# A change to a kernel

A Trainium2 kernel in Tile for eight cores. Each change is traced through the code before it is run; then its result is given, and at the end why.

## The reference

~~~python
import numpy as np
import jax
import jax.numpy as jnp
def _softmax(x, axis=-1):
    return jax.nn.softmax(x, axis=axis)
def _gelu(x):
    return jax.nn.gelu(x, approximate=True)
def _silu(x):
    return jax.nn.silu(x)
def _sigmoid(x):
    return jax.nn.sigmoid(x)
def _layernorm(x, axis=-1, eps=1e-05):
    m = jnp.mean(x, axis=axis, keepdims=True)
    v = jnp.var(x, axis=axis, keepdims=True)
    return (x - m) / jnp.sqrt(v + eps)
def _scatter_add(tgt, idx, src, axis=0):
    return tgt.at[idx].add(src)
def _segment_sum(src, seg, n):
    return jax.ops.segment_sum(src, seg, n)
kernel_name = 'mk_macaron_d1_jaxref_r4_f051a0'
def setup_float32(seed: int=0):
    np.random.seed(seed)
    _w = jnp.asarray
    def _L0_attn_setup():
        import jax, jax.numpy as jnp
        import numpy as np
        B, T, D = (2, 512, 512)
        QH, KVH = (16, 4)
        HD = D // QH
        def rotate_half(x):
            d = x.shape[-1] // 2
            return jnp.concatenate([-x[..., d:], x[..., :d]], axis=-1)
        def rope_tables(head_dim, seq_len, theta=10000.0):
            freqs = 1.0 / theta ** (jnp.arange(0, head_dim, 2, dtype=jnp.float32) / head_dim)
            t = jnp.arange(seq_len, dtype=jnp.float32)
            ang = t[:, None] * freqs[None, :]
            cos = jnp.tile(jnp.cos(ang), (1, 2))
            sin = jnp.tile(jnp.sin(ang), (1, 2))
            return (cos, sin)
        def apply_rope(x, cos, sin):
            c = cos[None, None, :, :]
            s = sin[None, None, :, :]
            return x * c + rotate_half(x) * s
        key = jax.random.key(0)
        kx, kq, kk, kv, ko = jax.random.split(key, 5)
        scale = D ** (-0.5)
        return {'x': jax.random.normal(kx, (B, T, D), dtype=jnp.float32), 'wq': jax.random.normal(kq, (D, D), dtype=jnp.float32) * scale, 'wk': jax.random.normal(kk, (D, KVH * HD), dtype=jnp.float32) * scale, 'wv': jax.random.normal(kv, (D, KVH * HD), dtype=jnp.float32) * scale, 'wo': jax.random.normal(ko, (D, D), dtype=jnp.float32) * scale}
    _L0_attn_in = _L0_attn_setup()
    def _L0_ffn_setup():
        import jax, jax.numpy as jnp
        import numpy as np
        N_EXPERTS = 8
        TOP_K = 2
        D_MODEL = 512
        D_FF = 256
        BATCH, SEQ = (2, 512)
        def _trunc_normal(key, shape, fan_in):
            std = jnp.sqrt(1.0 / 3.0) / jnp.sqrt(float(fan_in))
            return jax.random.truncated_normal(key, -2.0, 2.0, shape, dtype=jnp.float32) * std
        key = jax.random.key(0)
        kx, kr, k1, k2, k3 = jax.random.split(key, 5)
        x = jax.random.normal(kx, (BATCH, SEQ, D_MODEL), dtype=jnp.float32)
        router_w = jax.random.uniform(kr, (N_EXPERTS, D_MODEL), dtype=jnp.float32, minval=-1.0, maxval=1.0) / jnp.sqrt(float(D_MODEL))
        w1 = _trunc_normal(k1, (N_EXPERTS, D_MODEL, D_FF), D_MODEL)
        w2 = _trunc_normal(k2, (N_EXPERTS, D_MODEL, D_FF), D_MODEL)
        w3 = _trunc_normal(k3, (N_EXPERTS, D_FF, D_MODEL), D_FF)
        return {'x': x, 'router_w': router_w, 'w1': w1, 'w2': w2, 'w3': w3}
    _L0_ffn_in = _L0_ffn_setup()
    _d = {'L0_attn_x': _L0_attn_in['x'], 'L0_attn_wq': _L0_attn_in['wq'], 'L0_attn_wk': _L0_attn_in['wk'], 'L0_attn_wv': _L0_attn_in['wv'], 'L0_attn_wo': _L0_attn_in['wo'], 'L0_ffn_router_w': _L0_ffn_in['router_w'], 'L0_ffn_w1': _L0_ffn_in['w1'], 'L0_ffn_w2': _L0_ffn_in['w2'], 'L0_ffn_w3': _L0_ffn_in['w3']}
    _x0 = _d['L0_attn_x']
    _d['L0_attn_x'] = jax.random.normal(jax.random.fold_in(jax.random.key(0), 1), (1, 2048, 512), dtype=_x0.dtype)
    del _x0
    return _d
def reference_float32(L0_attn_x, L0_attn_wq, L0_attn_wk, L0_attn_wv, L0_attn_wo, L0_ffn_router_w, L0_ffn_w1, L0_ffn_w2, L0_ffn_w3):
    def _L0_attn_ref(x, wq, wk, wv, wo):
        import jax, jax.numpy as jnp
        import numpy as np
        B, T, D = (2, 512, 512)
        QH, KVH = (16, 4)
        HD = D // QH
        def rotate_half(x):
            d = x.shape[-1] // 2
            return jnp.concatenate([-x[..., d:], x[..., :d]], axis=-1)
        def rope_tables(head_dim, seq_len, theta=10000.0):
            freqs = 1.0 / theta ** (jnp.arange(0, head_dim, 2, dtype=jnp.float32) / head_dim)
            t = jnp.arange(seq_len, dtype=jnp.float32)
            ang = t[:, None] * freqs[None, :]
            cos = jnp.tile(jnp.cos(ang), (1, 2))
            sin = jnp.tile(jnp.sin(ang), (1, 2))
            return (cos, sin)
        def apply_rope(x, cos, sin):
            c = cos[None, None, :, :]
            s = sin[None, None, :, :]
            return x * c + rotate_half(x) * s
        b, t, d = x.shape
        cos, sin = rope_tables(HD, t)
        q = (x @ wq).reshape(b, t, QH, HD).transpose(0, 2, 1, 3)
        k = (x @ wk).reshape(b, t, KVH, HD).transpose(0, 2, 1, 3)
        v = (x @ wv).reshape(b, t, KVH, HD).transpose(0, 2, 1, 3)
        q = apply_rope(q, cos, sin)
        k = apply_rope(k, cos, sin)
        g = QH // KVH
        k = jnp.repeat(k, g, axis=1)
        v = jnp.repeat(v, g, axis=1)
        attn = jnp.einsum('bhqd,bhkd->bhqk', q, k) / np.sqrt(HD)
        mask = jnp.triu(jnp.ones((t, t), dtype=bool), k=1)
        attn = jnp.where(mask[None, None], -jnp.inf, attn)
        attn = jax.nn.softmax(attn, axis=-1)
        out = jnp.einsum('bhqk,bhkd->bhqd', attn, v)
        out = out.transpose(0, 2, 1, 3).reshape(b, t, d)
        return out @ wo
    def _L0_ffn_ref(x, router_w, w1, w2, w3):
        import jax, jax.numpy as jnp
        import numpy as np
        N_EXPERTS = 8
        TOP_K = 2
        D_MODEL = 512
        D_FF = 256
        BATCH, SEQ = (2, 512)
        def _trunc_normal(key, shape, fan_in):
            std = jnp.sqrt(1.0 / 3.0) / jnp.sqrt(float(fan_in))
            return jax.random.truncated_normal(key, -2.0, 2.0, shape, dtype=jnp.float32) * std
        B, S, D = x.shape
        xf = x.reshape(-1, D)
        n_tokens = xf.shape[0]
        logits = xf @ router_w.T
        topk_vals, topk_idx = jax.lax.top_k(logits, TOP_K)
        topk_weights = jax.nn.softmax(topk_vals, axis=-1)
        gate = jax.nn.silu(jnp.einsum('nd,edf->enf', xf, w1))
        value = jnp.einsum('nd,edf->enf', xf, w2)
        expert_out = jnp.einsum('enf,efd->end', gate * value, w3)
        tok = jnp.arange(n_tokens)[:, None]
        selected = expert_out[topk_idx, tok]
        out = jnp.sum(selected * topk_weights[..., None], axis=1)
        return out.reshape(B, S, D)
    x = L0_attn_x
    x = x + 0.5 * _L0_ffn_ref(_layernorm(x, axis=-1), L0_ffn_router_w, L0_ffn_w1, L0_ffn_w2, L0_ffn_w3)
    x = x + _L0_attn_ref(_layernorm(x, axis=-1), L0_attn_wq, L0_attn_wk, L0_attn_wv, L0_attn_wo)
    x = x + 0.5 * _L0_ffn_ref(_layernorm(x, axis=-1), L0_ffn_router_w, L0_ffn_w1, L0_ffn_w2, L0_ffn_w3)
    return x
_drawn_inputs = setup_float32
def setup_float32(seed=0):
    import zlib
    import numpy as np
    out = dict(_drawn_inputs(seed))
    spreads = {}
    factors = {}
    for name, (base, spread) in spreads.items():
        noise = np.random.default_rng([zlib.crc32(name.encode()), seed]).standard_normal(out[name].shape)
        drawn = base * np.exp(spread * noise) if base else spread * noise
        out[name] = jnp.asarray(drawn.astype(out[name].dtype))
    for name, factor in factors.items():
        out[name] = (out[name] * factor).astype(out[name].dtype)
    return out
def setup_inputs():
    return {k: jnp.asarray(v).astype(jnp.bfloat16) for k, v in setup_float32(0).items()}
def reference(**inputs):
    out = reference_float32(**{k: v.astype(jnp.float32) for k, v in inputs.items()})
    return jax.tree.map(lambda v: v.astype(jnp.bfloat16), out)
~~~

## The kernel

This version passes the check below.

~~~python
import math
import ml_dtypes
import numpy as np
from concourse import bass, mybir
F = mybir.dt.float32
B = mybir.dt.bfloat16
AF = mybir.ActivationFunctionType
AL = mybir.AluOpType
ENG = mybir.EngineType
T, D, QH, KVH, HD, G = 2048, 512, 16, 4, 32, 4
NE, DFF = 8, 256
NC_ = 8
TOK = T // NC_
P = 128
GROUPS = [list(range(8))]
EPS = 1e-5
SAFE = 60.0
def input_shard_spec():
    return {}
def _tables():
    freqs = 1.0 / 10000.0 ** (np.arange(0, HD, 2, dtype=np.float32) / HD)
    t = np.arange(T, dtype=np.float32)
    ang = t[:, None] * freqs[None, :]
    cos = np.tile(np.cos(ang), (1, 2))
    sin = np.tile(np.sin(ang), (1, 2))
    cs = np.zeros((NC_, P, 2 * TOK + 17), np.float32)
    for c in range(NC_):
        tok = 8 * np.arange(TOK) + c
        cs[c, :, :TOK] = np.tile(cos[tok].T, (4, 1))
        cs[c, :, TOK:2 * TOK] = np.tile(sin[tok].T, (4, 1))
        p = np.arange(P)
        tk = 8 * (p % 16) + p // 16
        tq = 8 * np.arange(16) + c
        cs[c, :, 2 * TOK:-1] = (tk[:, None] <= tq[None, :])
        cs[c, :, -1] = c
    rot = np.zeros((P, 2 * P + 4), np.float32)
    rot[:, :P] = np.eye(P)
    for g in range(4):
        for d in range(16):
            rot[g * 32 + d + 16, P + g * 32 + d] = -1.0
            rot[g * 32 + d, P + g * 32 + d + 16] = 1.0
        rot[g * 32:g * 32 + 32, 2 * P + g] = 1.0
    bf = ml_dtypes.bfloat16
    return cs.astype(bf), rot.astype(bf)
def kernel(tc, ins, outs):
    nc = tc.nc
    out = outs[0]
    x = ins["L0_attn_x"]
    cs_np, rot_np = _tables()
    cs_d = nc.inline_tensor(cs_np, name="rope_mask_tables")
    rot_d = nc.inline_tensor(rot_np, name="rot_ident")
    pid = nc.sync.partition_id()
    from contextlib import ExitStack
    with ExitStack() as es:
        cst = es.enter_context(tc.sbuf_pool(name="cst", bufs=1))
        wk_ = es.enter_context(tc.sbuf_pool(name="wrk", bufs=2))
        gd = es.enter_context(tc.sbuf_pool(name="gd", bufs=1))
        ps = es.enter_context(tc.psum_pool(name="ps", bufs=1))
        xr = x[0].rearrange("(j r) d -> r j d", r=NC_)
        xin = [cst.tile([P, D], B, name=f"xin{t}") for t in range(2)]
        w1 = [cst.tile([P, 4, DFF], B, name=f"w1_{e}") for e in range(NE)]
        w2 = [cst.tile([P, 4, DFF], B, name=f"w2_{e}") for e in range(NE)]
        w3 = [cst.tile([P, 2, D], B, name=f"w3_{e}") for e in range(NE)]
        src = [(w1, "L0_ffn_w1"), (w2, "L0_ffn_w2"), (w3, "L0_ffn_w3")]
        def load_w(eng, i, e):
            tl, nm = src[i]
            eng.dma_start(out=tl[e][:], in_=ins[nm][e].rearrange("(k p) f -> p k f", p=P))
        ri = cst.tile([P, 2 * P + 4], B, name="ri")
        rw = cst.tile([NE, D], B, name="rw")
        load_w(nc.scalar, 0, 0)
        nc.scalar.dma_start(out=ri[:], in_=rot_d[:, :])
        nc.scalar.dma_start(out=rw[:], in_=ins["L0_ffn_router_w"][:, :])
        for t in range(2):
            nc.sync.dma_start(out=xin[t][:], in_=xr[bass.ds(pid, 1), t * P:(t + 1) * P, :].rearrange("o p d -> (o p) d"))
        load_w(nc.sync, 1, 0)
        load_w(nc.sync, 2, 0)
        for e in range(1, NE):
            for i in range(3):
                load_w(nc.sync, i, e)
        wk = cst.tile([P, 4, P], B, name="wk")
        nc.sync.dma_start(out=wk[:], in_=ins["L0_attn_wk"].rearrange("(p k) f -> p k f", p=P))
        wv = cst.tile([P, 4, P], B, name="wv")
        nc.sync.dma_start(out=wv[:], in_=ins["L0_attn_wv"].rearrange("(p k) f -> p k f", p=P))
        cs = cst.tile([P, 2 * TOK + 17], B, name="cs")
        nc.sync.dma_start(out=cs[:], in_=cs_d[bass.ds(pid, 1), :, :].rearrange("o p d -> (o p) d"))
        wq = cst.tile([P, 4, D], B, name="wq")
        nc.sync.dma_start(out=wq[:], in_=ins["L0_attn_wq"].rearrange("(p k) f -> p k f", p=P))
        wo = cst.tile([P, 4, D], B, name="wo")
        nc.sync.dma_start(out=wo[:], in_=ins["L0_attn_wo"].rearrange("(k p) f -> p k f", p=P))
        es.enter_context(tc.manual_schedule(engines={ENG.PE, ENG.Activation, ENG.DVE, ENG.Pool}))
        ident = ri[:, 0:P]
        rotm = ri[:, P:2 * P]
        gsum = ri[:, 2 * P:]
        mtile = lambda name, shape=(P, 512), dt=F: ps.tile(list(shape), dt, name=name, tag="m", bufs=2)
        nhalf = cst.tile([P, 1], F, name="nhalf")
        nc.gpsimd.memset(nhalf[:], -0.5)
        t8 = []
        for t in range(2):
            q_ = cst.tile([P, 8], F, name=f"t8_{t}")
            nc.vector.memset(q_[:], 3.0e38)
            t8.append(q_)
        osl = cst.tile([P, 2 * QH * (HD + 1)], B, name="osl")
        nc.vector.memset(osl[:], 0.0)
        warm = osl[:, 0:D]
        def keep_warm(n):
            wps = mtile("wps")
            for i in range(n):
                nc.tensor.matmul(wps[:], warm[:, 0:P], warm, start=True, stop=True)
        keep_warm(11)
        KTa = cst.tile([P, 2, 8, NC_, 16], B, name="KT")
        KT = [KTa[:, t] for t in range(2)]
        VW = KVH * (HD + 1) + 2 * KVH
        VAa = cst.tile([P, 2, 8, VW], B, name="VA")
        VA = [VAa[:, t] for t in range(2)]
        ev = [cst.tile([P, 2, NC_, 256], B, name=f"ev{t}") for t in range(2)]
        cc = es.enter_context(tc.collective(
            replica_groups=GROUPS, shared_outs=[a[:] for a in [KTa, VAa] + ev], sems=7))
        scopy, vcopy = nc.scalar.copy, nc.vector.tensor_copy
        class Norm:
            def __init__(self, src):
                self.src = src
                self.mv = wk_.tile([P, 2], F, name="mv", tag="mv")
                self.ve = wk_.tile([P, 1], F, name="ve", tag="ve")
            def bn(self):
                self.st = wk_.tile([P, 6], F, name="st", tag="st")
                nc.vector.bn_stats(self.st[:], self.src)
                return self
            def aggr(self):
                nc.vector.bn_aggr(self.mv[:], self.st[:])
                nc.vector.tensor_scalar_add(self.ve[:], self.mv[:, 1:2], EPS)
                return self
            def stats(self):
                return self.bn().aggr()
            def rstd(self):
                self.rs = wk_.tile([P, 1], F, name="rs", tag="rs")
                nc.gpsimd.tensor_tensor(self.rs[:], self.ve[:], nhalf[:], op=AL.pow)
                return self
            def scale(self):
                self.xn = wk_.tile([P, D], B, name="xn", tag="xn")
                nc.vector.tensor_scalar(self.xn[:], self.src, self.mv[:, 0:1], self.rs[:], op0=AL.subtract, op1=AL.mult)
                return self
        def transpose_to(dst, xn, eng, eng2=None, strided=False):
            tp = mtile("tp", (P, 4, P), B)
            for k in range(4):
                nc.tensor.transpose(tp[:, k, :], xn[:, k::4] if strided else xn[:, k * P:(k + 1) * P], ident)
            if eng2:
                eng(dst[:, 0:2], tp[:, 0:2])
                eng2(dst[:, 2:4], tp[:, 2:4])
            else:
                eng(dst, tp[:])
        def router_logits(t, xnT):
            lg = mtile("lg", (P, NE))
            for k in range(4):
                nc.tensor.matmul(lg[:], xnT[:, k, :], rwT[:, k, :], start=(k == 0), stop=(k == 3))
            l = wk_.tile([P, NE], F, name="l", tag="l")
            nc.vector.tensor_copy(l[:], lg[:])
            return l
        def router_weights(t, l):
            m8 = wk_.tile([P, 8], F, name="m8", tag="m8")
            nc.vector.max(m8[:], l[:])
            mid = wk_.tile([P, 1], F, name="mid", tag="mid")
            nc.vector.tensor_scalar(mid[:], m8[:, 0:1], m8[:, 1:2], -0.5, op0=AL.add, op1=AL.mult)
            th = wk_.tile([P, NE], F, name="th", tag="th")
            nc.scalar.activation(th[:], l[:], AF.Tanh, bias=mid[:], scale=1.0)
            nc.vector.tensor_copy(t8[t][:, 0:2], m8[:, 0:2])
            r = wk_.tile([P, NE], F, name="r", tag="r")
            nc.vector.match_replace(r[:], t8[t][:], l[:], -3.0e38)
            sel = wk_.tile([P, NE], F, name="sel", tag="sel")
            nc.vector.tensor_tensor(sel[:], r[:], l[:], op=AL.not_equal)
            c0 = wk_.tile([P, NE], F, name="c0", tag="c0")
            nc.vector.scalar_tensor_tensor(c0[:], th[:], 1.0, sel[:], op0=AL.add, op1=AL.mult)
            c = wk_.tile([P, NE], B, name="c", tag="c")
            nc.vector.tensor_scalar(c[:], c0[:], 0.25, None, op0=AL.mult)
            return c
        def router_bcast(c, cb, eng, eng2=None):
            for h in range(2):
                cp = mtile("cp", (P, 4, P))
                for e in range(4):
                    nc.tensor.matmul(cp[:, e, :], c[:, 4 * h + e:4 * h + e + 1].to_broadcast([P, P]), ident, start=True, stop=True)
                (eng2 if h and eng2 else eng)(cb[:, 4 * h:4 * h + 4, :], cp[:])
        done = {}
        class Expert:
            def __init__(self, e, xnT, cb, tag):
                n = self.n = P
                self.e, self.xnT, self.cb = e, xnT, cb
                self.gv = ps.tile([P, 2, 2, n], F, name="gv", tag=tag, bufs=2)
            def mms(self, i, w):
                for f in range(2):
                    for k in range(4):
                        nc.tensor.matmul(self.gv[:, i, f, :], w[:, k, f * P:(f + 1) * P], self.xnT[:, k, :], start=(k == 0), stop=(k == 3))
            def mm(self, i):
                self.mms(i, (w1, w2)[i][self.e])
                return self
            def project(self):
                return self.mm(0).mm(1).silu()
            def silu(self):
                n = self.n
                th = wk_.tile([P, 2, n], F, name="fth", tag=f"fth{n}", bufs=3)
                nc.scalar.activation(th[:], self.gv[:, 0], AF.Tanh, scale=0.5)
                self.u = wk_.tile([P, 2, n], B, name="fu", tag=f"fu{n}", bufs=4)
                nc.vector.scalar_tensor_tensor(self.u[:], th[:], 1.0, self.gv[:, 0], op0=AL.add, op1=AL.mult)
                return self
            def combine(self):
                n = self.n
                uc = wk_.tile([P, 2, n], B, name="fuc", tag=f"fuc{n}", bufs=3)
                nc.vector.tensor_mul(uc[:], self.u[:], self.cb.unsqueeze(1).to_broadcast([P, 2, n]))
                self.h = wk_.tile([P, 2, n], B, name="fh", tag=f"fh{n}", bufs=12)
                nc.vector.scalar_tensor_tensor(self.h[:], uc[:], 0.5, self.gv[:, 1], op0=AL.mult, op1=AL.mult)
                return self
            def all(self):
                return self.project().combine()
            def down(self, accs):
                e, i = self.e, done.setdefault(id(accs), [0, accs])
                n = D // len(accs)
                for q, a in enumerate(accs):
                    self.down_part(a, slice(q * n, q * n + n), i[0])
                i[0] += 1
            def down_part(self, a, c, i):
                for f in range(2):
                    nc.tensor.matmul(a, self.h[:, f, :], w3[self.e][:, f, c], start=(i == 0 and f == 0), stop=(i == NE - 1 and f == 1))
        def ptile(name, tag, bufs=2):
            return ps.tile([P, D], F, name=name, tag=tag, bufs=bufs)
        xnTj = [cst.tile([P, 4, P], B, name=f"xnTj{t}") for t in range(2)]
        cbj = [cst.tile([P, NE, P], B, name=f"cbj{t}") for t in range(2)]
        def ffn1(e, t, tag="s"):
            return Expert(e, xnTj[t][:], cbj[t][:, e, :], tag)
        n0, n1 = [Norm(xin[t][:]) for t in range(2)]
        n0.stats().rstd()
        n1.bn()
        n0.scale()
        n1.aggr().rstd()
        n1.scale()
        rwT = cst.tile([P, 4, NE], B, name="rwT")
        rps = mtile("rps", (P, 4, NE), B)
        for k in range(4):
            nc.tensor.transpose(rps[:, k, :], rw[:, k * P:(k + 1) * P], ri[0:NE, 0:NE])
        nc.scalar.copy(rwT[:], rps[:])
        transpose_to(xnTj[0][:], n0.xn, scopy, vcopy)
        l0 = router_logits(0, xnTj[0][:])
        c0 = router_weights(0, l0)
        queue = [ffn1(0, 0).mm(0)]
        transpose_to(xnTj[1][:], n1.xn, scopy)
        queue[0].mm(1).silu()
        queue.append(ffn1(1, 0).project())
        router_bcast(c0, cbj[0][:], scopy)
        queue.append(ffn1(2, 0, "o").mm(0).mm(1))
        pd = []
        for kb in range(8):
            t_ = cst.tile([P, 4, 4, P], B, name=f"pd{kb}")
            if kb:
                nc.gpsimd.memset(t_[:, :, :, 0:16 * kb], 0.0)
            pd.append(t_)
        vb = [cst.tile([P, VW], B, name=f"vb{t}") for t in range(2)]
        vbh = [vb[t][:, 0:KVH * (HD + 1)].rearrange("p (g d) -> p g d", g=4) for t in range(2)]
        for t in range(2):
            nc.gpsimd.memset(vb[t][:], 1.0)
        exs = cst.tile([P, 2], F, name="exs")
        nc.gpsimd.memset(exs[:, 0:1], 1.0 / math.sqrt(HD))
        nc.gpsimd.memset(exs[:, 1:2], 0.0)
        acc1 = [[ptile(f"acc1{t}", "o")[:]] for t in range(2)]
        x1 = [cst.tile([P, D], F, name=f"x1_{t}") for t in range(2)]
        xnT2 = [cst.tile([P, 4, P], B, name=f"xnT2_{t}") for t in range(2)]
        for ex in queue[:2]:
            ex.combine()
        queue[2].silu().combine()
        queue.append(ffn1(3, 0, "m").all())
        c1 = router_weights(1, router_logits(1, xnTj[1][:]))
        queue.append(ffn1(4, 0).all())
        queue.pop(0).down(acc1[0])
        queue.append(ffn1(5, 0).all())
        queue.pop(0).down(acc1[0])
        router_bcast(c1, cbj[1][:], scopy)
        queue.pop(0).down(acc1[0])
        bq = [ffn1(0, 1).all()]
        queue.pop(0).down(acc1[0])
        for e in range(6, NE):
            queue.append(ffn1(e, 0).all())
            queue.pop(0).down(acc1[0])
        bq.append(ffn1(1, 1).all())
        def ffn1_b(e, tag="s"):
            bq.append(ffn1(e, 1, tag).all())
            bq.pop(0).down(acc1[1])
        while queue:
            queue.pop(0).down(acc1[0])
        nc.vector.tensor_add(x1[0][:], acc1[0][0], xin[0][:])
        nA = Norm(x1[0][:]).stats().rstd().scale()
        wkr = cst.tile([P, 4, KVH, 2, HD // 2], B, name="wkr")
        wkv = wk[:].rearrange("p k (g i d) -> p k g i d", g=4, i=2)
        for k in range(4):
            nc.gpsimd.tensor_scalar_mul(wkr[:, k, :, 0, :], wkv[:, k, :, 1, :], -1.0)
            nc.gpsimd.tensor_copy(wkr[:, k, :, 1, :], wkv[:, k, :, 0, :])
        ffn1_b(2)
        ffn1_b(3, "m")
        wqp = cst.tile([P, 4, 4, KVH, HD], B, name="wqp")
        for k in range(4):
            nc.vector.tensor_copy(wqp[:, k, :, :, :], wq[:, k, :].rearrange("p (g h d) -> p h g d", g=4, h=4))
        qza = cst.tile([P, 2, 4, 4, P], B, name="qz")
        qz = [qza[:, t] for t in range(2)]
        for t in range(2):
            nc.gpsimd.memset(qz[t], 0.0)
        kT = [cst.tile([P, P], B, name=f"kT{t}") for t in range(2)]
        qT = [cst.tile([P, 4, P], B, name=f"qT{t}") for t in range(2)]
        def cos_sin(t):
            return cs[:, t * P:(t + 1) * P], cs[:, TOK + t * P:TOK + (t + 1) * P]
        def kv(t):
            X = xnT2[t]
            cosb, sinb = cos_sin(t)
            pk = ps.tile([P, 3, P], F, name="pk", tag="m", bufs=2)
            for i in range(3):
                for k in range(4):
                    if i == 2:
                        nc.tensor.matmul(pk[:, 2, :], X[:, k, :], wv[:, k, :], start=(k == 0), stop=(k == 3))
                    else:
                        w = wk[:, k, :] if i == 0 else wkr[:, k].rearrange("p g i d -> p (g i d)")
                        nc.tensor.matmul(pk[:, i, :], w, X[:, k, :], start=(k == 0), stop=(k == 3))
            ka = wk_.tile([P, P], F, name="ka", tag="ka")
            kb_ = wk_.tile([P, P], F, name="kb", tag="kb")
            nc.scalar.copy(vbh[t][:, :, 0:HD], pk[:, 2, :].rearrange("p (g d) -> p g d", g=4))
            nc.vector.tensor_mul(ka[:], pk[:, 0, :], cosb)
            nc.vector.tensor_mul(kb_[:], pk[:, 1, :], sinb)
            nc.vector.tensor_add(kT[t][:], ka[:], kb_[:])
            n = cc.remote_dma_broadcast_einops(KT[t], kT[t][:], remote_sem=cc.sems[t], repeat="R p (k j) -> S p k R j", sizes={"k": 8})
            if t:
                cc.wait_inc(cc.sems[1], n, acquire=[KT[1]])
                nc.vector.tensor_mul(k2[1][:], kT[1][:], kT[1][:])
                return
            n += cc.remote_dma_broadcast_einops(VA[t], vb[t][:], remote_sem=cc.sems[t], repeat="R (k j) f -> S (R j) k f", sizes={"k": 8})
            cc.wait_inc(cc.sems[t], n, acquire=[KT[t], VA[t]])
            nc.gpsimd.tensor_mul(k2[0][:], kT[0][:], kT[0][:])
        k2 = [cst.tile([P, P], B, name=f"k2_{t}") for t in range(2)]
        def k_norms():
            nps = mtile("nps", (P, 8))
            for t in range(2):
                nc.tensor.matmul(nps[:, 4 * t:4 * t + 4], k2[t][:], gsum, start=True, stop=True)
            nc.vector.tensor_copy(vb[1][:, KVH * (HD + 1):], nps[:])
            n = cc.remote_dma_broadcast_einops(VA[1], vb[1][:], remote_sem=cc.sems[6], repeat="R (k j) f -> S (R j) k f", sizes={"k": 8})
            cc.wait_inc(cc.sems[6], n, acquire=[VA[1]])
        def q_proj(t, eng):
            X = xnT2[t]
            pq = ps.tile([P, 4, P], F, name="pq", tag="m", bufs=2)
            for h in range(4):
                for k in range(4):
                    nc.tensor.matmul(pq[:, h, :], wqp[:, k, h].rearrange("p g d -> p (g d)"), X[:, k, :], start=(k == 0), stop=(k == 3))
            qb = wk_.tile([P, 4, P], B, name="qb", tag="qb", bufs=1)
            eng(qb[:], pq[:])
            return qb
        def q_rope(t, qb, eng):
            cosb, sinb = cos_sin(t)
            pr = ps.tile([P, 4, P], F, name="pr", tag="m", bufs=2)
            nc.tensor.matmul(pr[:], rotm, qb[:], start=True, stop=True)
            a = wk_.tile([P, 4, P], B, name="ra", tag="ra", bufs=1)
            b_ = wk_.tile([P, 4, P], B, name="rb", tag="rb", bufs=1)
            nc.vector.tensor_mul(a[:], qb[:], cosb.unsqueeze(1).to_broadcast([P, 4, P]))
            nc.vector.tensor_mul(b_[:], pr[:], sinb.unsqueeze(1).to_broadcast([P, 4, P]))
            nc.vector.tensor_add(qT[t][:], a[:], b_[:])
            for g in range(4):
                rows = slice(32 * g, 32 * g + 32)
                (vcopy if g < 2 else eng)(qz[t][rows, g], qT[t][rows])
        qn = cst.tile([P, 2, QH], F, name="qn")
        mx = cst.tile([P, 2], B, name="mx")
        safe = cst.tile([1, 1], mybir.dt.int32, name="safe")
        q2 = xnTj
        def q_squares(t, eng):
            eng.tensor_mul(q2[t][:], qT[t][:], qT[t][:])
        def q_norms(t):
            nps = mtile("nqs", (P, 4, 4))
            for h in range(4):
                nc.tensor.matmul(nps[:, h, :], q2[t][:, h, :], gsum, start=True, stop=True)
            nc.vector.tensor_copy(qn[:, t, :], nps[:].rearrange("p h g -> p (h g)"))
        def bound_max():
            nc.vector.tensor_reduce(mx[:, 0:1], qn[:], axis=mybir.AxisListType.XY, op=AL.max)
            nc.vector.tensor_reduce(mx[:, 1:2], VA[1][:, :, KVH * (HD + 1):], axis=mybir.AxisListType.XY, op=AL.max)
        def bound():
            mp = mtile("mp", (1, 2, P), B)
            for i in range(2):
                nc.tensor.transpose(mp[:, i, :], mx[:, i:i + 1], ident)
            m2 = wk_.tile([1, 2], F, name="m2", tag="m2")
            nc.vector.tensor_reduce(m2[:], mp[:], axis=mybir.AxisListType.X, op=AL.max)
            nc.vector.tensor_scalar(safe[:], m2[:, 0:1], m2[:, 1:2], SAFE * SAFE * HD, op0=AL.mult, op1=AL.is_le)
        def guarded():
            f1 = lambda name, n=1: gd.tile([P, n], F, name=name)
            ws = wk_.tile([P, 1024], F, name="gw", tag="pt", bufs=4)
            io, ss, thr = ws[:, 0:512], ws[:, 512:1024], f1("thr", 8)
            m, m1, rd, oa = f1("gm"), f1("gm1"), f1("grd"), f1("goa", HD + 1)
            neg, pp, pT = [pd[i][:].rearrange("p g h n -> p (g h n)")[:, 0:512] for i in (1, 2, 3)]
            nc.gpsimd.iota(io, pattern=[[128, 4], [1, 8], [8, 16]], base=0, channel_multiplier=-8, allow_small_or_imprecise_dtypes=True)
            nc.gpsimd.iota(thr[:], pattern=[[8 * P, 2], [-512, 4]], base=0, channel_multiplier=0, allow_small_or_imprecise_dtypes=True)
            cf = f1("cf")
            nc.gpsimd.tensor_copy(cf[:], cs[:, 2 * TOK + 16:2 * TOK + 17])
            nc.vector.tensor_scalar(thr[:], thr[:], cf[:], None, op0=AL.add)
            ktf = KTa[:].rearrange("p t k r j -> p (t k r j)")
            vaf = VAa[:].rearrange("p t k f -> p (t k f)")
            qzf = qza[:].rearrange("p t g h n -> p (t g h n)")
            with tc.For_i(0, 2 * QH) as i:
                def scores(ch):
                    sp = mtile("gs")
                    nc.tensor.matmul(sp[:], qzf[:, bass.ds(i * P, P)], ktf[:, bass.ds(ch * 512, 512)], start=True, stop=True)
                    nc.vector.tensor_scalar(neg, io, thr[:, bass.ds((i // QH) * 4 + ch, 1)], -1e30, op0=AL.is_gt, op1=AL.mult)
                    nc.vector.scalar_tensor_tensor(ss, sp[:], 1.0 / math.sqrt(HD), neg, op0=AL.mult, op1=AL.add)
                nc.vector.memset(m[:], -3e38)
                nc.vector.memset(oa[:], 0.0)
                with tc.For_i(0, 4) as ch:
                    scores(ch)
                    nc.vector.tensor_reduce(m1[:], ss, axis=mybir.AxisListType.X, op=AL.max)
                    nc.vector.tensor_tensor(m[:], m[:], m1[:], op=AL.max)
                nc.vector.tensor_scalar_mul(m[:], m[:], -1.0)
                with tc.For_i(0, 4) as ch:
                    scores(ch)
                    nc.scalar.activation(pp, ss, AF.Exp, bias=m[:], scale=1.0)
                    tp = mtile("gt", (P, 4, P), B)
                    for k in range(4):
                        nc.tensor.transpose(tp[:, k, :], pp[:, k * P:k * P + P], ident)
                    nc.vector.tensor_copy(pT.rearrange("p (k n) -> p k n", k=4), tp[:])
                    op = mtile("go", (P, HD + 1))
                    for k in range(4):
                        nc.tensor.matmul(op[:], pT[:, k * P:k * P + P], vaf[:, bass.ds(ch * (4 * VW) + k * VW + ((i % QH) // G) * (HD + 1), HD + 1)], start=(k == 0), stop=(k == 3))
                    nc.vector.tensor_add(oa[:], oa[:], op[:])
                nc.vector.reciprocal(rd[:], oa[:, HD:HD + 1])
                nc.vector.tensor_scalar(osl[:, bass.ds(i * (HD + 1), HD + 1)], oa[:], rd[:], None, op0=AL.mult)
            n = QH * (HD + 1)
            nc.vector.tensor_copy(osb[0][:].rearrange("p (h d) -> p h d", h=QH), osl[:, 0:n].rearrange("p (h d) -> p h d", h=QH)[:, :, 0:HD])
            nc.vector.memset(exs[:, 0:1], 0.0)
            nc.vector.memset(exs[:, 1:2], -1e4)
            for kb in (7, 0, 1, 2, 3):
                nc.vector.memset(pd[kb][:], 0.0)
        transpose_to(xnT2[0][:], nA.xn, scopy, strided=True)
        ffn1_b(4)
        kv(0)
        ffn1_b(5)
        qb = q_proj(0, scopy)
        b6 = ffn1(6, 1).mm(0).mm(1)
        q_rope(0, qb, scopy)
        bq.append(b6.silu().combine())
        bq.pop(0).down(acc1[1])
        ffn1_b(7)
        bq.pop(0).down(acc1[1])
        scale = 1.0 / math.sqrt(HD)
        mask = cs[:, 2 * TOK:2 * TOK + 16]
        osb = [cst.tile([P, D], B, name=f"osb{t}") for t in range(2)]
        x2 = [cst.tile([P, D], F, name=f"x2_{t}") for t in range(2)]
        xnT3 = [cst.tile([P, 4, P], B, name=f"xnT3_{t}") for t in range(2)]
        cb2 = [cst.tile([P, NE, P], B, name=f"cb2_{t}") for t in range(2)]
        class Attention:
            def __init__(self, t, order, extra):
                self.t, self.order, self.extra = t, order, extra
                self.left = 2 * len(order)
                self.o = None
            def scores(self, kb, pt, gp):
                t = self.t
                lo = max(0, 16 * (kb - 8 * t))
                kt = KT[kb // 8]
                s = ps.tile([P, 2, 4, P], F, name="sc", tag="s", bufs=2)
                for gi in range(2):
                    g = 2 * gp + gi
                    if kb >= 8 * t:
                        nc.tensor.matmul(s[:, gi, :, lo:P], kt[:, kb % 8, :, :].rearrange("p r j -> p (r j)"), qz[t][:, g, :, lo:P], start=True, stop=True)
                    else:
                        nc.tensor.matmul(
                            s[:, gi, :, lo:P],
                            kt[32 * g:32 * g + 32, kb % 8, :, :].rearrange("p r j -> p (r j)"),
                            qT[t][32 * g:32 * g + 32, :, lo:P],
                            start=True, stop=True, tile_position=(32 * g, 0))
                nc.scalar.activation(pt[:, 2 * gp:2 * gp + 2, :, lo:P], s[:, :, :, lo:P], AF.Exp, scale=exs[:, 0:1] if t else scale, bias=exs[:, 1:2] if t else 0.0)
                if kb >= 8 * t:
                    dg = pt[:, 2 * gp:2 * gp + 2, :, lo:lo + 16].rearrange("p g h j -> p (g h) j")
                    nc.gpsimd.tensor_mul(dg, dg, mask.unsqueeze(1).to_broadcast([P, 8, 16]))
            def pv(self, kb, pt, gp):
                if self.o is None:
                    self.ob = [ps.tile([P, D], F, name=f"o{i}", tag="o", bufs=2) for i in range(2)]
                    self.o = [a[:, 0:8 * (HD + 1)].rearrange("p (h d) -> p h d", h=8) for a in self.ob]
                first = kb == self.order[0]
                if first and self.t:
                    nc.tensor.matmul(self.ob[gp][:, 0:8 * (HD + 1)], ident, osl[:, 8 * (HD + 1) * (2 + gp):8 * (HD + 1) * (3 + gp)], start=True, stop=False, skip_group_check=True)
                for h in range(8):
                    g = 2 * gp + h // 4
                    nc.tensor.matmul(self.o[gp][:, h, :], pt[:, g, h % 4, :], VA[kb // 8][:, kb % 8, g * (HD + 1):(g + 1) * (HD + 1)],
                                     start=(first and h == 0 and not self.t), stop=(kb == self.order[-1]), skip_group_check=True)
                self.left -= 1
                if self.left == 0:
                    for i in range(2):
                        rd = wk_.tile([P, 8, 1], F, name="rd", tag="rd")
                        nc.vector.reciprocal(rd[:], self.o[i][:, :, HD:HD + 1])
                        nc.vector.tensor_mul(osb[self.t][:, 256 * i:256 * i + 256].rearrange("p (h d) -> p h d", h=8), self.o[i][:, :, 0:HD], rd[:].to_broadcast([P, 8, HD]))
            def warm(self, gp, n):
                for _ in range(n):
                    nc.tensor.matmul(self.ob[gp][:, 8 * (HD + 1):D], warm[:, 0:P], warm[:, 8 * (HD + 1):D],
                                     start=False, stop=False, skip_group_check=True)
        def attention(parts):
            halves = []
            for at in parts:
                for i, kb in enumerate(at.order):
                    pt = pd[kb - 8 * at.t] if kb >= 8 * at.t else wk_.tile([P, 4, 4, P], B, name="pt", tag="pt", bufs=4)
                    for gp in range(2):
                        at.scores(kb, pt, gp)
                        halves.append((at, kb, pt, gp))
                        last = None
                        if len(halves) > 3:
                            last = halves.pop(0)
                            last[0].pv(*last[1:])
                        n = at.extra(i, gp)
                        if n and last and last[0].left:
                            last[0].warm(last[3], n)
            for at, *hf in halves:
                at.pv(*hf)
        def out_proj(t, eng, eng2=None):
            oT = wk_.tile([P, 4, P], B, name="oT", tag="oT")
            transpose_to(oT[:], osb[t], eng, eng2)
            return oT
        def out_proj2(t, oT):
            po = mtile("po")
            for k in range(4):
                nc.tensor.matmul(po[:], oT[:, k, :], wo[:, k, :], start=(k == 0), stop=(k == 3))
            nc.vector.tensor_add(x2[t][:], po[:], x1[t][:])
            return Norm(x2[t][:])
        box = {}
        def extra_a(i, part):
            at = (i, part)
            if at == (0, 1):
                bq.pop(0).down(acc1[1])
                nc.vector.tensor_add(x1[1][:], acc1[1][0], xin[1][:])
                box["n"] = Norm(x1[1][:]).stats()
            elif at == (1, 0):
                box["n"].rstd()
                return 2
            elif at == (1, 1):
                box["n"].scale()
                q_squares(0, nc.gpsimd)
                return 2
            elif at == (3, 0):
                transpose_to(xnT2[1][:], box["n"].xn, vcopy, strided=True)
            elif at == (3, 1):
                kv(1)
            elif at == (4, 1):
                box["qb"] = q_proj(1, vcopy)
            elif at == (5, 1):
                q_rope(1, box["qb"], nc.gpsimd.tensor_copy)
                q_squares(1, nc.vector)
            elif at == (1, 0):
                pass
            elif at == (5, 0):
                k_norms()
                q_norms(0)
            elif at == (7, 0):
                q_norms(1)
            elif at == (7, 1):
                bound_max()
        x1h = [cst.tile([P, D], B, name=f"x1h{q}") for q in range(2)]
        ha = []
        def ffn2_a(e, tag="m"):
            return Expert(e, xnT3[0][:], cb2[0][:, e, :], tag)
        def extra_b(i, part):
            if i >= 8:
                if i < 16:
                    if part == 0:
                        ha.append(ffn2_a(i - 8).mm(0))
                    else:
                        ha[-1].mm(1).silu().combine()
                if (i, part) == (9, 0):
                    nc.vector.tensor_copy(x1h[0][:], x1[1][:])
                    nc.vector.tensor_sub(x1h[1][:], x1[1][:], x1h[0][:])
                return 0
            at = (i, part)
            if at == (0, 0):
                bound()
            elif at == (1, 0):
                ok = nc.values_load(safe[0:1, 0:1], min_val=0, max_val=1)
                with tc.If(ok < 1):
                    guarded()
            elif at == (2, 0):
                box["oT"] = out_proj(0, vcopy)
            elif at == (2, 1):
                box["n"] = out_proj2(0, box["oT"]).stats()
            elif at == (3, 0):
                box["n"].rstd()
            elif at == (3, 1):
                box["n"].scale()
            elif at == (5, 0):
                transpose_to(xnT3[0][:], box["n"].xn, vcopy)
            elif at == (5, 1):
                box["l"] = router_logits(0, xnT3[0][:])
            elif at == (6, 0):
                box["c"] = router_weights(0, box["l"])
            elif at == (7, 1):
                router_bcast(box["c"], cb2[0][:], vcopy)
        attention([Attention(0, [7, 0, 6, 1, 5, 2, 4, 3], extra_a), Attention(1, [15, 8, 14, 9, 13, 10, 12, 11] + list(range(8)), extra_b)])
        yb = [cst.tile([P, D], B, name=f"yb{t}") for t in range(2)]
        ov = out[0].rearrange("(t p r) d -> t p r d", t=2, r=NC_)
        def finish(t, acc, h, sem):
            c = slice(256 * h, 256 * h + 256)
            nc.vector.tensor_add(yb[t][:, c], acc, x2[t][:, c])
            n = cc.remote_dma_broadcast_einops(ev[t][:, h], yb[t][:, c], remote_sem=cc.sems[sem], repeat="R p f -> S p R f")
            cc.wait_inc(cc.sems[sem], n, acquire=[ev[t][:, h]])
            nc.sync.dma_start(out=ov[t][:, :, c], in_=ev[t][:, h])
        accA = [ptile("accA", "s")[:]]
        po = ptile("po", "s")
        for q in range(2):
            nc.tensor.matmul(po[:], ident, x1h[q][:], start=(q == 0), stop=False)
        for e in range(2):
            ha[e].down(accA)
        oT = wk_.tile([P, 4, P], B, name="oT", tag="oT")
        transpose_to(oT[:], osb[1], scopy, vcopy)
        ha[2].down(accA)
        for k in range(4):
            nc.tensor.matmul(po[:], oT[:, k, :], wo[:, k, :], start=False, stop=(k == 3))
        nB = Norm(po[:]).stats().rstd().scale()
        nc.scalar.copy(x2[1][:], po[:])
        for e in range(3, NE):
            ha[e].down(accA)
        transpose_to(xnT3[1][:], nB.xn, scopy, vcopy)
        def ffn2_b(e):
            return Expert(e, xnT3[1][:], cb2[1][:, e, :], "s" if e in (2, 3) else "m" if e in (5, 7) else "o")
        cB = router_weights(1, router_logits(1, xnT3[1][:]))
        for h in range(2):
            finish(0, accA[0][:, 256 * h:256 * h + 256], h, 2 + h)
        hb = [ffn2_b(e).project() for e in range(2)]
        router_bcast(cB, cb2[1][:], scopy, vcopy)
        hb.append(ffn2_b(2).project())
        for ex in hb:
            ex.combine()
        accB2 = ps.tile([P, 2, 512], F, name="accB", tag="s", bufs=2)
        accB = [accB2[:, h, 0:256] for h in range(2)]
        for e in range(3, NE):
            hb.append(ffn2_b(e).all())
            hb[e - 3].down(accB)
        for ex in hb[-3:-1]:
            ex.down(accB)
        for h in range(2):
            hb[-1].down_part(accB[h], slice(256 * h, 256 * h + 256), NE - 1)
            finish(1, accB[h], h, 4 + h)
~~~

## The check

Each version is built for the chip and then run in the instruction-level simulator with its race detector on. The run must end, and the outputs must be finite and agree with the reference within bounds. A version can fail by a data race, a semaphore race, a deadlock, NaN or inf, wrong values, a read of memory that it has not written, or a refusal by the build. The simulator fills memory that was never written with NaN and refuses most reads of bytes that still belong to an earlier tile. Tile gives a tile its slot at its first write; tiles of one tag take their slots in the order in which the code first writes them, while other ready work may be reordered; a deadlock over slots is found when the kernel is built.

## Change 1, to the kernel above

~~~diff
--- before.py
+++ after.py
@@ -109,12 +109,12 @@
         keep_warm(11)
         KTa = cst.tile([P, 2, 8, NC_, 16], B, name="KT")
         KT = [KTa[:, t] for t in range(2)]
-        VW = KVH * (HD + 1) + 2 * KVH
+        VW = KVH * (HD + 1) + KVH
         VAa = cst.tile([P, 2, 8, VW], B, name="VA")
         VA = [VAa[:, t] for t in range(2)]
         ev = [cst.tile([P, 2, NC_, 256], B, name=f"ev{t}") for t in range(2)]
         cc = es.enter_context(tc.collective(
-            replica_groups=GROUPS, shared_outs=[a[:] for a in [KTa, VAa] + ev], sems=7))
+            replica_groups=GROUPS, shared_outs=[a[:] for a in [KTa, VAa] + ev], sems=6))
         scopy, vcopy = nc.scalar.copy, nc.vector.tensor_copy
         class Norm:
             def __init__(self, src):
@@ -254,9 +254,10 @@
         vbh = [vb[t][:, 0:KVH * (HD + 1)].rearrange("p (g d) -> p g d", g=4) for t in range(2)]
         for t in range(2):
             nc.gpsimd.memset(vb[t][:], 1.0)
-        exs = cst.tile([P, 2], F, name="exs")
-        nc.gpsimd.memset(exs[:, 0:1], 1.0 / math.sqrt(HD))
-        nc.gpsimd.memset(exs[:, 1:2], 0.0)
+        exb = cst.tile([P, 1], F, name="exb")
+        nc.gpsimd.memset(exb[:], 0.0)
+        one4 = cst.tile([4, P], B, name="one4")
+        nc.gpsimd.memset(one4[:], 1.0)
         acc1 = [[ptile(f"acc1{t}", "o")[:]] for t in range(2)]
         x1 = [cst.tile([P, D], F, name=f"x1_{t}") for t in range(2)]
         xnT2 = [cst.tile([P, 4, P], B, name=f"xnT2_{t}") for t in range(2)]
@@ -319,22 +320,16 @@
             nc.vector.tensor_mul(ka[:], pk[:, 0, :], cosb)
             nc.vector.tensor_mul(kb_[:], pk[:, 1, :], sinb)
             nc.vector.tensor_add(kT[t][:], ka[:], kb_[:])
-            n = cc.remote_dma_broadcast_einops(KT[t], kT[t][:], remote_sem=cc.sems[t], repeat="R p (k j) -> S p k R j", sizes={"k": 8})
-            if t:
-                cc.wait_inc(cc.sems[1], n, acquire=[KT[1]])
-                nc.vector.tensor_mul(k2[1][:], kT[1][:], kT[1][:])
-                return
-            n += cc.remote_dma_broadcast_einops(VA[t], vb[t][:], remote_sem=cc.sems[t], repeat="R (k j) f -> S (R j) k f", sizes={"k": 8})
+            box["n"] = cc.remote_dma_broadcast_einops(KT[t], kT[t][:], remote_sem=cc.sems[t], repeat="R p (k j) -> S p k R j", sizes={"k": 8})
+            nc.vector.tensor_mul(k2[t][:], kT[t][:], kT[t][:])
+        k2 = [cst.tile([P, P], B, name=f"k2_{t}") for t in range(2)]
+        box = {}
+        def v_send(t, eng):
+            nps = mtile("nps", (P, 4))
+            nc.tensor.matmul(nps[:], k2[t][:], gsum, start=True, stop=True)
+            eng(vb[t][:, KVH * (HD + 1):], nps[:])
+            n = box["n"] + cc.remote_dma_broadcast_einops(VA[t], vb[t][:], remote_sem=cc.sems[t], repeat="R (k j) f -> S (R j) k f", sizes={"k": 8})
             cc.wait_inc(cc.sems[t], n, acquire=[KT[t], VA[t]])
-            nc.gpsimd.tensor_mul(k2[0][:], kT[0][:], kT[0][:])
-        k2 = [cst.tile([P, P], B, name=f"k2_{t}") for t in range(2)]
-        def k_norms():
-            nps = mtile("nps", (P, 8))
-            for t in range(2):
-                nc.tensor.matmul(nps[:, 4 * t:4 * t + 4], k2[t][:], gsum, start=True, stop=True)
-            nc.vector.tensor_copy(vb[1][:, KVH * (HD + 1):], nps[:])
-            n = cc.remote_dma_broadcast_einops(VA[1], vb[1][:], remote_sem=cc.sems[6], repeat="R (k j) f -> S (R j) k f", sizes={"k": 8})
-            cc.wait_inc(cc.sems[6], n, acquire=[VA[1]])
         def q_proj(t, eng):
             X = xnT2[t]
             pq = ps.tile([P, 4, P], F, name="pq", tag="m", bufs=2)
@@ -356,27 +351,39 @@
             for g in range(4):
                 rows = slice(32 * g, 32 * g + 32)
                 (vcopy if g < 2 else eng)(qz[t][rows, g], qT[t][rows])
-        qn = cst.tile([P, 2, QH], F, name="qn")
-        mx = cst.tile([P, 2], B, name="mx")
+        qm = cst.tile([4, 2], F, name="qm")
+        dg4 = cst.tile([4, 2, 4], B, name="dg4")
+        qg = cst.tile([P, 2, KVH], F, name="qg")
+        sb = cst.tile([P, 24], F, name="sb")
+        fx = cst.tile([P, 24], F, name="fx")
+        mx = cst.tile([P, 1], B, name="mx")
         safe = cst.tile([1, 1], mybir.dt.int32, name="safe")
         q2 = xnTj
         def q_squares(t, eng):
             eng.tensor_mul(q2[t][:], qT[t][:], qT[t][:])
-        def q_norms(t):
-            nps = mtile("nqs", (P, 4, 4))
-            for h in range(4):
-                nc.tensor.matmul(nps[:, h, :], q2[t][:, h, :], gsum, start=True, stop=True)
-            nc.vector.tensor_copy(qn[:, t, :], nps[:].rearrange("p h g -> p (h g)"))
+        def q_max(t):
+            nq = mtile("nq", (4, D))
+            nc.tensor.matmul(nq[:], gsum, q2[t][:], start=True, stop=True)
+            nc.vector.tensor_reduce(qm[:, t:t + 1], nq[:], axis=mybir.AxisListType.X, op=AL.max)
+            nc.vector.tensor_scalar(dg4[:, t], ident[0:4, 0:4], qm[:, t:t + 1], None, op0=AL.mult)
+        def q_bcast(t):
+            qp = mtile("qp", (P, 4))
+            nc.tensor.matmul(qp[:], one4[:], dg4[:, t], start=True, stop=True)
+            nc.vector.tensor_copy(qg[:, t], qp[:])
+        def key_bounds(t):
+            c, n = slice(8 * t, 24 * t + 8 * (1 - t)), 8 * (t + 1)
+            pr = wk_.tile([P, 16, KVH], F, name="kpr", tag="kpr", bufs=1)
+            nc.vector.tensor_mul(pr[:, 0:n], VAa[:, 0:t + 1, :, KVH * (HD + 1):].rearrange("p t k g -> p (t k) g"), qg[:, t].unsqueeze(1).to_broadcast([P, n, KVH]))
+            nc.vector.tensor_reduce(sb[:, c], pr[:, 0:n], axis=mybir.AxisListType.X, op=AL.max)
+            nc.vector.tensor_scalar(fx[:, c], sb[:, c], SAFE * SAFE * HD, 1.0 / math.sqrt(HD), op0=AL.is_le, op1=AL.mult)
         def bound_max():
-            nc.vector.tensor_reduce(mx[:, 0:1], qn[:], axis=mybir.AxisListType.XY, op=AL.max)
-            nc.vector.tensor_reduce(mx[:, 1:2], VA[1][:, :, KVH * (HD + 1):], axis=mybir.AxisListType.XY, op=AL.max)
+            nc.vector.tensor_reduce(mx[:], sb[:], axis=mybir.AxisListType.X, op=AL.max)
         def bound():
-            mp = mtile("mp", (1, 2, P), B)
-            for i in range(2):
-                nc.tensor.transpose(mp[:, i, :], mx[:, i:i + 1], ident)
-            m2 = wk_.tile([1, 2], F, name="m2", tag="m2")
+            mp = mtile("mp", (1, P), B)
+            nc.tensor.transpose(mp[:], mx[:], ident)
+            m2 = wk_.tile([1, 1], F, name="m2", tag="m2")
             nc.vector.tensor_reduce(m2[:], mp[:], axis=mybir.AxisListType.X, op=AL.max)
-            nc.vector.tensor_scalar(safe[:], m2[:, 0:1], m2[:, 1:2], SAFE * SAFE * HD, op0=AL.mult, op1=AL.is_le)
+            nc.vector.tensor_scalar(safe[:], m2[:], SAFE * SAFE * HD, None, op0=AL.is_le)
         def guarded():
             f1 = lambda name, n=1: gd.tile([P, n], F, name=name)
             ws = wk_.tile([P, 1024], F, name="gw", tag="pt", bufs=4)
@@ -419,22 +426,30 @@
                 nc.vector.tensor_scalar(osl[:, bass.ds(i * (HD + 1), HD + 1)], oa[:], rd[:], None, op0=AL.mult)
             n = QH * (HD + 1)
             nc.vector.tensor_copy(osb[0][:].rearrange("p (h d) -> p h d", h=QH), osl[:, 0:n].rearrange("p (h d) -> p h d", h=QH)[:, :, 0:HD])
-            nc.vector.memset(exs[:, 0:1], 0.0)
-            nc.vector.memset(exs[:, 1:2], -1e4)
+            nc.vector.memset(fx[:, 8:24], 0.0)
+            nc.vector.memset(exb[:], -1e4)
             for kb in (7, 0, 1, 2, 3):
                 nc.vector.memset(pd[kb][:], 0.0)
         transpose_to(xnT2[0][:], nA.xn, scopy, strided=True)
         ffn1_b(4)
         kv(0)
-        ffn1_b(5)
+        b5 = ffn1(5, 1).mm(0).mm(1).silu()
+        bq.pop(0).down(acc1[1])
+        v_send(0, scopy)
         qb = q_proj(0, scopy)
+        bq.append(b5.combine())
         b6 = ffn1(6, 1).mm(0).mm(1)
         q_rope(0, qb, scopy)
+        q_squares(0, nc.gpsimd)
         bq.append(b6.silu().combine())
         bq.pop(0).down(acc1[1])
-        ffn1_b(7)
+        b7 = ffn1(7, 1).mm(0).mm(1)
+        q_max(0)
+        bq.append(b7.silu().combine())
         bq.pop(0).down(acc1[1])
-        scale = 1.0 / math.sqrt(HD)
+        q_bcast(0)
+        bq.pop(0).down(acc1[1])
+        key_bounds(0)
         mask = cs[:, 2 * TOK:2 * TOK + 16]
         osb = [cst.tile([P, D], B, name=f"osb{t}") for t in range(2)]
         x2 = [cst.tile([P, D], F, name=f"x2_{t}") for t in range(2)]
@@ -460,7 +475,7 @@
                             kt[32 * g:32 * g + 32, kb % 8, :, :].rearrange("p r j -> p (r j)"),
                             qT[t][32 * g:32 * g + 32, :, lo:P],
                             start=True, stop=True, tile_position=(32 * g, 0))
-                nc.scalar.activation(pt[:, 2 * gp:2 * gp + 2, :, lo:P], s[:, :, :, lo:P], AF.Exp, scale=exs[:, 0:1] if t else scale, bias=exs[:, 1:2] if t else 0.0)
+                nc.scalar.activation(pt[:, 2 * gp:2 * gp + 2, :, lo:P], s[:, :, :, lo:P], AF.Exp, scale=fx[:, 8 * t + kb:8 * t + kb + 1], bias=exb[:] if t else 0.0)
                 if kb >= 8 * t:
                     dg = pt[:, 2 * gp:2 * gp + 2, :, lo:lo + 16].rearrange("p g h j -> p (g h) j")
                     nc.gpsimd.tensor_mul(dg, dg, mask.unsqueeze(1).to_broadcast([P, 8, 16]))
@@ -512,7 +527,6 @@
                 nc.tensor.matmul(po[:], oT[:, k, :], wo[:, k, :], start=(k == 0), stop=(k == 3))
             nc.vector.tensor_add(x2[t][:], po[:], x1[t][:])
             return Norm(x2[t][:])
-        box = {}
         def extra_a(i, part):
             at = (i, part)
             if at == (0, 1):
@@ -524,7 +538,6 @@
                 return 2
             elif at == (1, 1):
                 box["n"].scale()
-                q_squares(0, nc.gpsimd)
                 return 2
             elif at == (3, 0):
                 transpose_to(xnT2[1][:], box["n"].xn, vcopy, strided=True)
@@ -535,14 +548,14 @@
             elif at == (5, 1):
                 q_rope(1, box["qb"], nc.gpsimd.tensor_copy)
                 q_squares(1, nc.vector)
-            elif at == (1, 0):
-                pass
             elif at == (5, 0):
-                k_norms()
-                q_norms(0)
-            elif at == (7, 0):
-                q_norms(1)
+                v_send(1, vcopy)
+            elif at == (6, 0):
+                q_max(1)
+            elif at == (6, 1):
+                q_bcast(1)
             elif at == (7, 1):
+                key_bounds(1)
                 bound_max()
         x1h = [cst.tile([P, D], B, name=f"x1h{q}") for q in range(2)]
         ha = []
~~~

### Trace

1. Hunks in order.
- `VW` goes from 140 to 136, so `VAa`, `vb` and `guarded`'s stride shrink; `sems` 7 to 6.
- `exs` becomes `exb` [P,1]; new `one4` [4,P] bf16.
- `kv` sends only KT, stores the count in `box["n"]` and squares K on the Vector engine; new `v_send` puts norms in `vb[t]`, sends VA and waits on `sems[t]`.
- `qn` and `q_norms` give way to `q_max`, `q_bcast`, `key_bounds` with `qm`, `dg4`, `qg`, `sb`, `fx` [P,24], `kpr`; `mx` is one column.
- `guarded` clears `fx[:, 8:24]` and sets `exb`.
- Experts 5 to 7 of token tile 1 are interleaved with the new calls.
- The exp takes `scale=fx[:, 8*t+kb]`; `box = {}` moves up; `extra_a` is rescheduled.

2. Column counts. KVH*(HD+1) = 132, so the norm columns are 132:136, four of them. `nps` is (P,4), matching `vb[t][:, 132:]`. `guarded` indexes by the name `VW`: ch*4*136 + k*136 + g*33, reaching at most 3*544+3*136+99+33 = 2172 < 2176. `vbh` still takes the first 132. Consistent.

3. Semaphores. Uses are `cc.sems[t]` (0, 1) and `finish` with 2, 3, 4, 5. Index 6 appeared only in the deleted `k_norms`. Can the wait on `sems[1]` pass on KT increments alone? It waits for `n = box["n"] + ...`, the sum of both sends, and no other increment targets that semaphore. The full total needs every send. Closed.

4. `box["n"]` holds two kinds of thing. Before attention: `kv(0)` stores a count, and `v_send(0)` reads it with no writer between. In `extra_a`: (0,1) stores a Norm, (1,0), (1,1) and (3,0) use it, then (3,1) `kv(1)` stores a count. (4,1) writes only `"qb"`; (5,0) `v_send(1)` reads the count. `extra_b` stores a Norm at (2,1), after all of `extra_a`. The name `box` is bound before the first call of `kv`. No confusion of types.

5. Is KT read before acquisition? The wait for KT[0] moved into `v_send(0)`, which precedes the first scores. Attention 0 uses kb 0..7, so `KT[0]` only. KT[1] is first read by Attention 1's kb=15, after `v_send(1)` at (5,0). k2 now reads the local `kT[t]`, as before. `vb[t]` columns 0:132 come from `kv`'s Scalar copy, its ones from the memset, and 132:136 from `eng(...)` ahead of the send.

6. New readers of VA. `key_bounds(0)` reads `VAa[:, 0:1]` after the wait with `acquire=[KT[0], VA[0]]`. `key_bounds(1)` at (7,1) reads both halves after (5,0). The rearrange `p t k g -> p (t k) g` merges strides 1088 and 136; 8*136 = 1088, so it is one dimension of 16.

7. Do the `fx` indices agree? t=0: c = 0:8, n = 8. t=1: c = 8:24, n = 16. The exp reads column kb (0..7) for t=0 and 8+kb (8..23) for t=1. First trip kb=7 reads column 7; Attention 1's first, kb=15, reads 23; its last, kb=7, reads 15. All were written: 0:8 before attention, 8:24 at (7,1), whose `extra` runs before Attention 1's first scores. `sb` is complete at `bound_max`.

8. Partition meaning. VA is laid out `S (R j) k f`, so partition R*16+j, column k is a key. Scores use stationary `kt[..., kb % 8]` as `(r j)`, so the output partition is the same key. A per-partition scale is therefore per key, and sum |k_g|² against max |q_g|² is matched by group g through `gsum`. ScalarE takes scale and bias as immediates or per-partition pointers, per the Trainium skill's page ScalarE: Activation LUTs, so an fp32 scale pointer with bias 0.0 is a legal form.

9. Values. q and k entries are about unit variance, so squared norms are near 32 and perhaps 100 at most; the product is near 10^4 against 60²*32 = 115200. `fx` is then 1/sqrt(32) in every entry, the old `scale`, and `safe` is 1. In the guarded branch `fx[:, 8:24]`=0 with bias -1e4 gives exp = 0, as the old `exs` did; `fx[:, 0:8]` is no longer needed then because Attention 0's scores are past. bf16 rounding in `dg4` cannot move the test.

10. Operands of the q chain. `nq` is [4,512] fp32, one bank: stationary `gsum` [128,4], moving `q2[t][:]` [128,4,128], 512 columns. The output is 2-D while the moving operand is 3-D; the element counts agree, and no printed line shows whether the builder compares ranks. That stays a small doubt. `tensor_reduce` gives [4,1]; `dg4[:, t]` = ident[0:4,0:4] times a pointer scalar, [4,4]. Then `one4` [4,128] against [4,4] gives qp[p,g] = qm[g]. All start at partition 0, so the quadrant hazard has no opening. GpSimd touches only SBUF (`q_squares(0, nc.gpsimd)`), never PSUM.

11. Overwriting `xnTj`. `q_squares(0)` now runs before b7, writing `xnTj[0]`. b7 is `ffn1(7, 1)`, which reads `xnTj[1]`. Tile 0's experts all ended earlier. `q_squares(1)` is at (5,1), after b7. `qT[0]` is complete after `q_rope(0)`. Harmless.

12. PSUM slots. Tag "s", two slots: expert 4, then b5, b6, b7. b6 takes expert 4's slot, combined in `ffn1_b(4)`; b7 takes b5's slot, whose `b5.combine()` is emitted before b6's matmuls. The attention's `sc` tiles follow combines of b6 and b7. Tag "m": nps, pq, pr, nq, qp each have their readers directly after the writer; in `extra_a` the same. No slot awaits a later instruction of the same queue.
The queue of experts: bq = [3,4] after `ffn1_b(4)`; pop 3, append 5, append 6, pop 4, append 7, pop 5, pop 6; expert 7 remains for (0,1). Each is taken once in order, so `stop` falls on the last.

13. Cross-core cycle? `key_bounds(0)` stalls the Vector engine until VA[0] arrives from all cores. Each core's send depends on work issued earlier, such as `k2[0]`, the norm matmul and a Scalar copy, and not on `key_bounds(0)`. No ring of waits.

14. SBUF in bytes per partition, tiles rounded to 32. Constants: weights w1–w3 49152, wk, wv, wq, wo 10240, wkr and wqp 5120, pd 32768, ev 16384, KT, VA and qz 16640, remaining large tiles 39200, small ones 736, giving 170240. Work pool: pt 16384, expert tiles 12800, xn 2048, ka/kb 2048, qb/ra/rb 3072, oT 2048, kpr 256, smalls 896, giving 39552. Guard pool 320. Total 210112, against about 208 KiB. Growth is about 544 bytes; it fits.

15. Weighing. Riskiest is the KT/VA split over one semaphore, closed by `n = box["n"] + ...` with both ranges in `acquire`. The remaining doubts are the unequal ranks of `nq` and its moving operand, and unseen builder checks. The forecast is that the version passes.

Verdict before the run: it passes the check (chance of passing: 83 in 100).

### Result

The version passed the check.

## Why change 1 passed

A near version produced NaN or inf:

~~~text
concourse.bass_interp.WorkerFailure: Worker process crashed during simulation: 1 (exit code 1), 2 (exit code 1), 3 (exit code 1), 4 (exit code 1), 5 (exit code 1), 6 (exit code 1), 7 (exit code 1), 8 (exit code 1)
Worker 1 raised bass_rust.NonfiniteError: dt.float32@sc_879_set+112:[[1024, 128], [128, 8], [1, 16]]_acted has 4748 nonfinite elements, 28.9794921875%
(The other workers' errors are in this exception's `raised`, and on stderr.)
~~~

From that version to this one (the hunks that bear on the fault; 7 others are left out):

~~~diff
--- before.py
+++ after.py
@@ -357,25 +352,37 @@
                 rows = slice(32 * g, 32 * g + 32)
                 (vcopy if g < 2 else eng)(qz[t][rows, g], qT[t][rows])
-        qn = cst.tile([P, 2, QH], F, name="qn")
-        mx = cst.tile([P, 2], B, name="mx")
+        qm = cst.tile([4, 2], F, name="qm")
+        dg4 = cst.tile([4, 2, 4], B, name="dg4")
+        qg = cst.tile([P, 2, KVH], F, name="qg")
+        sb = cst.tile([P, 24], F, name="sb")
+        fx = cst.tile([P, 24], F, name="fx")
+        mx = cst.tile([P, 1], B, name="mx")
         safe = cst.tile([1, 1], mybir.dt.int32, name="safe")
         q2 = xnTj
         def q_squares(t, eng):
             eng.tensor_mul(q2[t][:], qT[t][:], qT[t][:])
-        def q_norms(t):
-            nps = mtile("nqs", (P, 4, 4))
-            for h in range(4):
-                nc.tensor.matmul(nps[:, h, :], q2[t][:, h, :], gsum, start=True, stop=True)
-            nc.vector.tensor_copy(qn[:, t, :], nps[:].rearrange("p h g -> p (h g)"))
+        def q_max(t):
+            nq = mtile("nq", (4, D))
+            nc.tensor.matmul(nq[:], gsum, q2[t][:], start=True, stop=True)
+            nc.vector.tensor_reduce(qm[:, t:t + 1], nq[:], axis=mybir.AxisListType.X, op=AL.max)
+            nc.vector.tensor_scalar(dg4[:, t], ident[0:4, 0:4], qm[:, t:t + 1], None, op0=AL.mult)
+        def q_bcast(t):
+            qp = mtile("qp", (P, 4))
+            nc.tensor.matmul(qp[:], one4[:], dg4[:, t], start=True, stop=True)
+            nc.vector.tensor_copy(qg[:, t], qp[:])
+        def key_bounds(t):
+            c, n = slice(8 * t, 24 * t + 8 * (1 - t)), 8 * (t + 1)
+            pr = wk_.tile([P, 16, KVH], F, name="kpr", tag="kpr", bufs=1)
+            nc.vector.tensor_mul(pr[:, 0:n], VAa[:, 0:t + 1, :, KVH * (HD + 1):].rearrange("p t k g -> p (t k) g"), qg[:, t].unsqueeze(1).to_broadcast([P, n, KVH]))
+            nc.vector.tensor_reduce(sb[:, c], pr[:, 0:n], axis=mybir.AxisListType.X, op=AL.max)
+            nc.vector.tensor_scalar(fx[:, c], sb[:, c], SAFE * SAFE * HD, 1.0 / math.sqrt(HD), op0=AL.is_le, op1=AL.mult)
         def bound_max():
-            nc.vector.tensor_reduce(mx[:, 0:1], qn[:], axis=mybir.AxisListType.XY, op=AL.max)
-            nc.vector.tensor_reduce(mx[:, 1:2], VA[1][:, :, KVH * (HD + 1):], axis=mybir.AxisListType.XY, op=AL.max)
+            nc.vector.tensor_reduce(mx[:], sb[:], axis=mybir.AxisListType.X, op=AL.max)
         def bound():
-            mp = mtile("mp", (1, 2, P), B)
-            for i in range(2):
-                nc.tensor.transpose(mp[:, i, :], mx[:, i:i + 1], ident)
-            m2 = wk_.tile([1, 2], F, name="m2", tag="m2")
+            mp = mtile("mp", (1, P), B)
+            nc.tensor.transpose(mp[:], mx[:], ident)
+            m2 = wk_.tile([1, 1], F, name="m2", tag="m2")
             nc.vector.tensor_reduce(m2[:], mp[:], axis=mybir.AxisListType.X, op=AL.max)
-            nc.vector.tensor_scalar(safe[:], m2[:, 0:1], m2[:, 1:2], -1.0, op0=AL.mult, op1=AL.is_le)
+            nc.vector.tensor_scalar(safe[:], m2[:], SAFE * SAFE * HD, None, op0=AL.is_le)
         def guarded():
             f1 = lambda name, n=1: gd.tile([P, n], F, name=name)
@@ -427,13 +434,21 @@
         ffn1_b(4)
         kv(0)
-        ffn1_b(5)
+        b5 = ffn1(5, 1).mm(0).mm(1).silu()
+        bq.pop(0).down(acc1[1])
+        v_send(0, scopy)
         qb = q_proj(0, scopy)
+        bq.append(b5.combine())
         b6 = ffn1(6, 1).mm(0).mm(1)
         q_rope(0, qb, scopy)
+        q_squares(0, nc.gpsimd)
         bq.append(b6.silu().combine())
         bq.pop(0).down(acc1[1])
-        ffn1_b(7)
+        b7 = ffn1(7, 1).mm(0).mm(1)
+        q_max(0)
+        bq.append(b7.silu().combine())
         bq.pop(0).down(acc1[1])
-        scale = 30.0
+        q_bcast(0)
+        bq.pop(0).down(acc1[1])
+        key_bounds(0)
         mask = cs[:, 2 * TOK:2 * TOK + 16]
         osb = [cst.tile([P, D], B, name=f"osb{t}") for t in range(2)]
@@ -461,5 +476,5 @@
                             qT[t][32 * g:32 * g + 32, :, lo:P],
                             start=True, stop=True, tile_position=(32 * g, 0))
-                nc.scalar.activation(pt[:, 2 * gp:2 * gp + 2, :, lo:P], s[:, :, :, lo:P], AF.Exp, scale=exs[:, 0:1] if t else scale, bias=exs[:, 1:2] if t else 0.0)
+                nc.scalar.activation(pt[:, 2 * gp:2 * gp + 2, :, lo:P], s[:, :, :, lo:P], AF.Exp, scale=fx[:, 8 * t + kb:8 * t + kb + 1], bias=exb[:] if t else 0.0)
                 if kb >= 8 * t:
                     dg = pt[:, 2 * gp:2 * gp + 2, :, lo:lo + 16].rearrange("p g h j -> p (g h) j")
~~~

The easiest break was the exponent of Attention 0. Its scores run before `bound()` and the `tc.If`, so `guarded` cannot keep them finite. The code's rule is that the exp's argument stays below fp32 overflow (about 88.7). Now `fx` holds `1.0 / math.sqrt(HD)` only where `sb` is at most `SAFE * SAFE * HD`, otherwise 0. `sb` is the largest per-group product of squared key norm and maximum squared query norm, so a passed key's scaled score is at most about 60, apart from bf16 rounding. A rejected key gives exp(0).

`key_bounds(0)` writes `fx[:, 0:8]` after `v_send(0)` declares VA[0]'s count, and its read waits for that count. Column kb and the partition order `(R j)` match the scores' keys.

The near version had `scale = 30.0` for tile 0, with no bound before the exp. Its message names `sc_879_set+112` with pattern `[[1024, 128], [128, 8], [1, 16]]`. That fits the first trip, kb=7, where lo = 112: 128*8*16 = 16384 elements, of which 4748 is 28.98 percent. Raw scores of spread near 5.7 exceed 88.7/30, about 3, in roughly that share. Its threshold of `-1.0` would have sent the run to `guarded`, but Attention 0's exps come before that branch. The kernel before change 1 passed with the immediate 1/sqrt(HD), protected there only by the inputs' size.

On a chip. No chip run of this version is shown, and a pass in the simulator leaves that open.

The trace in hindsight. No step's conclusion is false here. Steps 1, 3, 5 and 6 speak of `cc.wait_inc` as a wait; the call only declares the count, and the later reads of the buffers in `acquire` wait for it. Steps 7 to 9 decided it: `fx` columns are written before their exp, each partition matches its key, and the inputs' squared-norm product near 10^4 lies under 115200, so each entry equals the old scale. The recount of step 14 gives the same 210112 bytes and 544 bytes of growth. The result settles the open doubts of steps 10 and 15: the build takes the 2-D `nq` against the 3-D `q2[t][:]`, and no unseen builder check refused. Step 9 rested on input size and left unsaid that the bound also holds for other inputs.

To carry over. When a change moves or replaces an exponent's scale, check that a bound is computed before the first exp that uses it, not only before a fallback taken later.
